# A change to a kernel

A Trainium2 kernel in raw Bass. Each change is traced through the code before it is run; then its result is given, and at the end why.

## The inputs

From the reference program:

~~~python
kernel_name = 'mk_adj_resnorm_d1_adj_r2_e5d22d'
_drawn_inputs = setup_inputs
def setup_inputs(seed: int=0):
    np.random.seed(seed)
    _w = jnp.asarray
    def _rec_inputs():
        import jax
        import jax.numpy as jnp
        _gk = jax.random.key(seed)
        x = 0.0002141 + 1 * jax.random.normal(jax.random.fold_in(_gk, 1), (128, 64, 384), jnp.float32)
        _a = jax.random.bernoulli(jax.random.fold_in(_gk, 2), 0.125, (128, 64, 64))
        _a = jnp.logical_or(_a, jnp.swapaxes(_a, -1, -2))
        _a = jnp.logical_or(_a, jnp.eye(64, dtype=bool))
        adj = _a.astype(jnp.int32)
        return (x, adj)
    x, adj = _rec_inputs()
    def _L0_gnn_setup():
        import jax, jax.numpy as jnp
        import numpy as np
        B, S, HID, DEP, DS, NTYPES = (8, 128, 384, 64, 384, 45)
        NEG = -1000000000.0
        key = jax.random.key(seed)
        ks = jax.random.split(key, 10)
        sc = lambda fan_in: 1.0 / np.sqrt(fan_in)
        return {'h': jax.random.normal(ks[0], (B, S, HID), dtype=jnp.float32), 'dep_type_matrix': jax.random.randint(ks[1], (B, S, S), 0, NTYPES), 'dep_emb_table': jax.random.normal(ks[2], (NTYPES, DEP), dtype=jnp.float32), 'W1_w': jax.random.normal(ks[3], (HID + DEP, DS), dtype=jnp.float32) * sc(HID + DEP), 'W1_b': jnp.zeros((DS,), dtype=jnp.float32), 'W2_w': jax.random.normal(ks[4], (HID + DEP, DS), dtype=jnp.float32) * sc(HID + DEP), 'W2_b': jnp.zeros((DS,), dtype=jnp.float32), 'gcn_w': jax.random.normal(ks[5], (HID, HID), dtype=jnp.float32) * sc(HID), 'gcn_b': jnp.zeros((HID,), dtype=jnp.float32), 'Wo_w': jax.random.normal(ks[6], (DS, HID), dtype=jnp.float32) * sc(DS), 'Wo_b': jnp.zeros((HID,), dtype=jnp.float32)}
    _L0_gnn_all = _L0_gnn_setup()
    _L0_gnn_in = {k: v for k, v in _L0_gnn_all.items() if k in ('dep_emb_table', 'W1_w', 'W1_b', 'W2_w', 'W2_b', 'gcn_w', 'gcn_b', 'Wo_w', 'Wo_b')}
    del _L0_gnn_all
    return {'x': x, 'adj': adj, 'L0_gnn_dep_emb_table': _L0_gnn_in['dep_emb_table'], 'L0_gnn_W1_w': _L0_gnn_in['W1_w'], 'L0_gnn_W1_b': _L0_gnn_in['W1_b'], 'L0_gnn_W2_w': _L0_gnn_in['W2_w'], 'L0_gnn_W2_b': _L0_gnn_in['W2_b'], 'L0_gnn_gcn_w': _L0_gnn_in['gcn_w'], 'L0_gnn_gcn_b': _L0_gnn_in['gcn_b'], 'L0_gnn_Wo_w': _L0_gnn_in['Wo_w'], 'L0_gnn_Wo_b': _L0_gnn_in['Wo_b']}
def setup_inputs(seed=0):
    import zlib
    import numpy as np
    out = dict(_drawn_inputs(seed))
    spreads = {'L0_gnn_W1_b': (0.0, 0.1),
     'L0_gnn_W2_b': (0.0, 0.1),
     'L0_gnn_gcn_b': (0.0, 0.1),
     'L0_gnn_Wo_b': (0.0, 0.1)}
    factors = {}
    for name, (base, spread) in spreads.items():
        noise = np.random.default_rng([zlib.crc32(name.encode()), seed]).standard_normal(out[name].shape)
        drawn = base * np.exp(spread * noise) if base else spread * noise
        out[name] = jnp.asarray(drawn.astype(out[name].dtype))
    for name, factor in factors.items():
        out[name] = (out[name] * factor).astype(out[name].dtype)
    return out
~~~

## The kernel

This version passes the check below. Parts that the changes do not touch are left out, as marked.

~~~python
from contextlib import ExitStack
import concourse.bass as bass
from concourse import mybir
F32 = mybir.dt.float32
F32R = mybir.dt.float32r
I32 = mybir.dt.int32
ALU = mybir.AluOpType
ACT = mybir.ActivationFunctionType
AX_X = mybir.AxisListType.X
AX_XY = mybir.AxisListType.XY
P = 128
NEG = 1.0e9
EPS = 1e-5
WARM_UP = 3
def gnn_layernorm_kernel(nc, x, x_t, adj, adj_t, edge, biases, w1_t, w2_t, gcn_w, wo_w, wo_b, out):
    HID, TOKENS = x_t.shape
    NODES = adj.shape[2]
    EDIM, NTYPES = edge.shape[0], edge.shape[1] - 2 * HID
    C = HID // P
    PAIRS = 4
    GT = PAIRS * P
    GROUPS = TOKENS // GT
    HALVES = PAIRS // 2
    HW = HID + 2
    MIX = PAIRS * NODES
    LAST = GROUPS - 1
# ... lines 27 to 36 left out
    with ExitStack() as ctx:
        def sb(name, shape, dt=F32):
            return ctx.enter_context(nc.sbuf_tensor(name, shape, dt))
        def sem(name):
            return ctx.enter_context(nc.semaphore(name))
# ... lines 42 to 71 left out
        srow = sb("srow", [P, PAIRS])
        rel = sb("rel", [P, PAIRS, NODES])
        nmax = sb("nmax", [P, PAIRS])
        prob = sb("prob", [P, PAIRS, NODES])
# ... lines 76 to 78 left out
        weights = sb("weights", [P, PAIRS, NODES])
        at_sb = sb("at_sb", [P, MIX])
        hs_sb = sb("hs_sb", [P, C, GT])
        hs_hi = sb("hs_hi", [P, C, GT], F32R)
# ... lines 83 to 94 left out
        general = sb("general", [1, 1], I32)
        kinds = sb("kinds", [P, NTYPES], I32)
        ones = sb("ones", [P, 1])
        c1_all = sb("c1_all", [P, C, NTYPES])
        c2_all = sb("c2_all", [P, C, NTYPES])
        c12_all = sb("c12_all", [P, C, NTYPES])
        u_all = sb("u_all", [P, C, NTYPES])
        r_all = sb("r_all", [P, C, NTYPES])
        k_all = sb("k_all", [P, NTYPES])
        xu_sb = sb("xu_sb", [P, NTYPES])
        xr_sb = sb("xr_sb", [P, NTYPES])
        onehot = sb("onehot", [P, NODES, NTYPES])
        pick_u = sb("pick_u", [P, NODES])
        pick_r = sb("pick_r", [P, P])
        edges = sb("edges", [P, NODES])
        banks = ctx.enter_context(nc.psum_tensor("banks", [P, 8, 512], F32))
        bank = [banks[:, i, :] for i in range(8)]
        PROJ_BANK = [bank[4], bank[2], bank[3]]
        MIX_BANK = ((6, 6, 4), (7, 7, 5))
        VALUE_BANK = bank[1:5]
        score = bank[0]
        M_BANK = bank[5:8]
        PROJ0_BANK = bank[5:8]
        PROJ1_BANK = [bank[5], bank[2], bank[3]]
        C_BANK = bank[3], bank[4]
        edge_loaded = [sem(f"edge_loaded{i}") for i in range(2)]
        emb_ready = sem("emb_ready")
        bias_loaded = sem("bias_loaded")
        w12_loaded = [sem(f"w12_loaded{c}") for c in range(C)]
        gcn_loaded = sem("gcn_loaded")
        wob_loaded = sem("wob_loaded")
        wo_loaded = sem("wo_loaded")
        xt0_loaded = sem("xt0_loaded")
        xt_loaded = [sem(f"xt_loaded{i}") for i in range(2)]
        x_loaded = [sem(f"x_loaded{i}") for i in range(2)]
        adj_loaded = [sem(f"adj_loaded{i}") for i in range(2)]
        stored = [sem(f"stored{i}") for i in range(2)]
        max_zero = sem("max_zero")
        adjmax = sem("adjmax")
        rowmax_ready = sem("rowmax_ready")
        rowmax_mm = sem("rowmax_mm")
        allmax_ready = sem("allmax_ready")
        general_ready = sem("general_ready")
        ident_zero = sem("ident_zero")
        ident_ready = sem("ident_ready")
        warm_zero = sem("warm_zero")
        ones_ready = sem("ones_ready")
# ... lines 142 to 160 left out
        proj_mm = sem("proj_mm")
        gt_ready = sem("gt_ready")
        score_mm = sem("score_mm")
        value_mm = sem("value_mm")
        hg_ready = sem("hg_ready")
        srow_ready = sem("srow_ready")
        masked = sem("masked")
        expd = sem("expd")
        normed = sem("normed")
        turn_mm = sem("turn_mm")
        at_ready = sem("at_ready")
        mix_begun = sem("mix_begun")
        mix_mm = sem("mix_mm")
        hsr = sem("hsr")
        hshi = sem("hshi")
        hslo = sem("hslo")
        out_mm = sem("out_mm")
        added = sem("added")
        statd = sem("statd")
        aggrd = sem("aggrd")
# ... lines 181 to 214 left out
        def is_general(eng):
            eng.wait_ge(general_ready, 1)
            return eng.value_load(general[0:1, 0:1], min_val=0, max_val=1) > 0
        def f32(ap):
            return ap.bitcast(F32)
        def out_bank(g, q):
            if static(g, LAST - 2) and HALVES <= q:
                return bank[q - 1]
            if static(g, LAST - 1):
                return bank[(3, 1, 2, 3)[q]]
            if static(g, LAST):
                return bank[q + 1]
            return bank[(5, 6, 7, 1)[q]]
        def column(g, q):
            return q + PAIRS * max(g - (LAST - 2), 0) if isinstance(g, int) else q
        def x_home(g, slot):
            if static(g, LAST):
                return xt_sb[:, 0].rearrange("p c t -> p (c t)").rearrange("p (q d) -> p q d", d=HID)
            return x_sb[:, slot]
        def y_home(g, slot):
            if static(g, LAST):
                return xt_sb[:, 1].rearrange("p c t -> p (c t)").rearrange("p (q d) -> p q d", d=HID)
            return y_sb[:, slot]
        def hs_home(g):
            return (xt_hi[:, 0], xt_lo[:, 0]) if static(g, LAST - 1) else (hs_hi, hs_lo)
        def run(eng, body):
            body(0, 0)
            body(1, 1)
            with eng.Fori(0, (GROUPS - 4) // 2) as i:
                body(2 * i + 2, 0)
                body(2 * i + 3, 1)
            body(LAST - 1, 0)
            body(LAST, 1)
        def static(g, n):
            return isinstance(g, int) and g == n
        def before(g, n):
            return not isinstance(g, int) or g < n
        def half(g, slot):
            return g // 2 if isinstance(g, int) else (g - slot) // 2
        STORES = [HALVES * (GROUPS // 2), HALVES * (GROUPS // 2 - 1) + PAIRS]
        block = ctx.enter_context(nc.Block())
        @block.sync
        def _(sp):
            def load_adj(g, slot):
                for e in range(2):
                    sp.dma_start(adj_sb[e * NODES:(e + 1) * NODES, slot], adj_rows[g][e]).then_inc(adj_loaded[slot], 16)
# ... lines 261 to 274 left out
            def body(g, par):
                if before(g, GROUPS - 2):
                    sp.wait_ge(score_mm, g + 1)
                    sp.wait_ge(xlo, g + 1)
                    sp.dma_start(xt_sb[:, par], xt_cols[g + 2]).then_inc(xt_loaded[par], 16)
                    sp.wait_ge(masked, 3 * (g + 1))
                    sp.wait_ge(adjmax, g + 1)
                    load_adj(g + 2, par)
                if not static(g, 0):
                    if before(g, LAST - 1):
                        sp.wait_ge(added, PAIRS * g)
                        sp.dma_start(x_sb[:, 1 - par], x_rows[g + 1]).then_inc(x_loaded[1 - par], 16)
                    elif static(g, LAST - 1):
                        sp.wait_ge(score_mm, g + 1)
                        sp.wait_ge(xlo, g + 1)
                        sp.dma_start(x_home(LAST, 1), x_rows[LAST]).then_inc(x_loaded[1], 16)
                    for h in range(HALVES):
                        qs = slice(2 * h, 2 * h + 2)
                        if static(g, LAST - 1) and h == 1:
                            continue
                        if static(g, LAST):
                            if h == 0:
                                sp.wait_ge(y_end, 1)
                                sp.dma_start(out_rows[g - 2][:, 2:4], y_sb[:, par, 2:4]).then_inc(stored[par], 16)
                            sp.wait_ge(y_end, h + 2)
                        else:
                            sp.wait_ge(y_ready, HALVES * (g - 1) + h + 1)
                        sp.dma_start(out_rows[g - 1][:, qs], y_sb[:, 1 - par, qs]).then_inc(stored[1 - par], 16)
            sp.dma_start(x_sb[:, 1], x_rows[1]).then_inc(x_loaded[1], 16)
            run(sp, body)
            for q in range(PAIRS):
                if q < PAIRS - 1:
                    sp.wait_ge(y_end, q + 4)
                else:
                    sp.wait_ge(y_ready, HALVES * (LAST - 1))
                sp.dma_start(out_rows[LAST][:, q], y_home(LAST, 1)[:, q]).then_inc(stored[1], 16)
# ... lines 311 to 321 left out
                    sp.wait_ge(pair_y_ready, n + 1)
                    sp.dma_start(out_pair[n], y_sb[:, 0, 0, :]).then_inc(pair_stored, 16)
                sp.wait_ge(pair_stored, 1 + 16 * (TOKENS // P))
        @block.tensor
        def _(pe):
            def three(acc, a_hi, a_lo, b_hi, b_lo, first, last):
                pe.matmul(acc, a_hi, b_hi, start=first, stop=False)
                pe.matmul(acc, a_hi, b_lo, start=False, stop=False)
                return pe.matmul(acc, a_lo, b_hi, start=False, stop=last)
            def proj(g, par, into=PROJ_BANK):
                if not (static(g, 0) or static(g, 1)):
                    pe.wait_ge(hg_ready, PAIRS * (g + 1))
                for f in range(C):
                    if static(g, 1) and 0 < f:
                        pe.wait_ge(hg_ready, PAIRS + f + 1)
                    fs = slice(f * P, (f + 1) * P)
                    for c in range(C):
                        mm = three(into[f][:, 0:GT], m_hi[:, c, fs], m_lo[:, c, fs],
                                   xt_hi[:, par, c, :], xt_lo[:, par, c, :], c == 0, c == C - 1)
                    mm.then_inc(proj_mm, 1)
            def score_stage(g, par):
                pe.wait_ge(gt_ready, C * (g + 1))
                for n in range(PAIRS):
                    for c in range(C):
                        for e in range(2):
                            q, h = HALVES * e + n // 2, n % 2
                            ts = slice(q * P + h * NODES, q * P + (h + 1) * NODES)
                            mm = pe.matmul(score[e * NODES:(e + 1) * NODES, n * NODES:(n + 1) * NODES],
                                           gt_sb[:, c, ts], xt_sb[:, par, c, ts], start=(c == 0), stop=(c == C - 1))
                mm.then_inc(score_mm, 1)
            def value(g, par, q):
                if static(g, 0):
                    if q == 0:
                        pe.wait_ge(xt0_lo, 1)
                    elif q == 2:
                        pe.wait_ge(xlo, 1)
                elif q == 0:
                    pe.wait_ge(xlo, g + 1)
                    if static(g, 1):
                        pe.wait_ge(hg_ready, PAIRS)
                    elif not static(g, 2):
                        pe.wait_ge(added, PAIRS * (g - 2))
                elif q == 3 and not static(g, 1):
                    pe.wait_ge(hshi, C * (g - 1))
                ts = slice(q * P, (q + 1) * P)
                for c in range(C):
                    if static(g, 0) and q == 0:
                        pe.wait_ge(gcn_lo_ready, C + c + 1)
                    mm = three(VALUE_BANK[q][:, 0:HW], xt_hi[:, par, c, ts], xt_lo[:, par, c, ts],
                               gcn_hi[:, c, :], gcn_lo[:, c, :], c == 0, c == C - 1)
                mm.then_inc(value_mm, 1)
            def turned(q):
                at = q % HALVES * P + q // HALVES * NODES
                return slice(at, at + NODES)
            def turn(g):
                pe.wait_ge(normed, 2 * (g + 1))
                for v in range(HALVES):
                    mm = pe.transpose(score[:, v * P:(v + 1) * P],
                                      weights[:, 2 * v:2 * v + 2, :].rearrange("p h n -> p (h n)"), ident[:])
                mm.then_inc(turn_mm, 1)
            def mix(g, par):
                pe.wait_ge(at_ready, g + 1)
                pe.wait_ge(hg_ready, PAIRS * (g + 1))
                if not static(g, LAST):
                    pe.wait_ge(gt_ready, C * (g + 1) + 1)
                    if not static(g, 0):
                        pe.wait_ge(added, PAIRS * (g - 1) + (2 if static(g, LAST - 1) else 3))
                pe.sem_inc(mix_begun, 1)
                def pass_of(*streams):
                    for q in range(PAIRS):
                        for f, h in streams:
                            at = MIX * (f % 2)
                            rows = slice(h * NODES, (h + 1) * NODES)
                            for e in range(2):
                                mm = pe.matmul(
                                    bank[MIX_BANK[h][f]][e * NODES:(e + 1) * NODES, at + q * NODES:at + (q + 1) * NODES],
                                    hg_sb[rows, par, q, f * P + e * NODES:f * P + (e + 1) * NODES],
                                    at_sb[rows, turned(q)], start=True, stop=True)
                    return mm
                pass_of((0, 1), (2, 0))
                pass_of((1, 1), (0, 0))
                pass_of((2, 1), (1, 0)).then_inc(mix_mm, 1)
            def out_high(g, q, c):
                ts = slice(q * P, (q + 1) * P)
                acc = out_bank(g, q)[:, 0:HID]
                pe.matmul(acc, hs_home(g)[0][:, c, ts], wo_hi[:, c, :], start=(c == 0), stop=False)
                pe.matmul(acc, hs_home(g)[0][:, c, ts], wo_lo[:, c, :], start=False, stop=False)
            def out_low(g, q, c):
                ts = slice(q * P, (q + 1) * P)
                mm = pe.matmul(out_bank(g, q)[:, 0:HID], hs_home(g)[1][:, c, ts], wo_hi[:, c, :],
                               start=False, stop=(c == C - 1))
                if c == C - 1:
                    mm.then_inc(out_mm, 1)
            def warm(n):
                for _ in range(n):
                    pe.matmul(VALUE_BANK[0][:, 0:HID], attn[:, 0, :], attn[:, 0:C, :].rearrange("p q n -> p (q n)"),
                              start=True, stop=True)
# ... lines 419 to 423 left out
            for c in range(C):
                for n, w, emb in ((0, w1e_sb, emb1_sb), (1, w2e_sb, emb2_sb)):
                    mm = pe.matmul(C_BANK[n][:, c:c + 1], w[:, c * P:(c + 1) * P], emb[:, 1:2], start=True, stop=True)
            mm.then_inc(c_mm, 1)
            for c in range(C):
                pe.wait_ge(w12_loaded[c], 32)
                if c == 0:
                    pe.wait_ge(c2_ready, 1)
                for d in range(C):
                    mm = pe.matmul(M_BANK[d][:, 0:HID + 1], w1t_sb[:, c, d * P:(d + 1) * P], w2t_sb[:, c, :],
                                   start=(c == 0), stop=(c == C - 1))
                    if c == C - 1:
                        mm.then_inc(m_mm, 1)
            def r_stage(d):
                for c in range(C):
                    pe.matmul(score[:, d:d + 1], w2t_sb[:, c, d * P:(d + 1) * P], c1_sb[:, c:c + 1],
                              start=(c == 0), stop=(c == C - 1))
            pe.wait_ge(c1_ready, 1)
            r_stage(0)
            r_stage(1)
            value(0, 0, 0)
            r_stage(2)
            pe.wait_ge(ones_ready, 1)
            pe.wait_ge(c12_sb_ready, 1)
            pe.matmul(score[:, C:2 * C], ones[:].to_broadcast([P, P]), c12_sb[:],
                      start=True, stop=True).then_inc(rk_mm, 1)
            value(0, 0, 1)
            pe.wait_ge(m_lo_ready, C)
            pe.wait_ge(xlo, 1)
            proj(0, 0, PROJ0_BANK)
            value(0, 0, 2)
            value(0, 0, 3)
            def out(g, qs):
                for q in qs:
                    if q == 0 and not static(g, LAST - 1):
                        pe.wait_ge(hslo, C * (g + 1))
                    if static(g, LAST - 2) and q == 2:
                        pe.wait_ge(hg_ready, PAIRS * LAST + 1)
                    elif static(g, LAST - 1) and 0 < q:
                        pe.wait_ge(added, PAIRS * (g - 1) + q + 2)
                    elif q == PAIRS - 1 and before(g, LAST - 2):
                        pe.wait_ge(hg_ready, PAIRS * (g + 2) + 1)
                    for c in range(C):
                        if static(g, LAST - 1) and q == 0:
                            pe.wait_ge(hshi, C * LAST if c == 0 else C * g + c + 1)
                        out_high(g, q, c)
                        if static(g, LAST - 1) and q == 0:
                            pe.wait_ge(hslo, C * g + c + 1)
                        out_low(g, q, c)
            def out_last(g):
                for c in range(C):
                    pe.wait_ge(hshi, C * g + c + 1)
                    for q in range(2):
                        if c == 0:
                            pe.wait_ge(added, PAIRS * (g - 1) + q + 2)
                        out_high(g, q, c)
                    pe.wait_ge(hslo, C * g + c + 1)
                    for q in range(2):
                        out_low(g, q, c)
                pe.wait_ge(added, PAIRS * g)
                for q in range(2, PAIRS):
                    for c in range(C):
                        out_high(g, q, c)
                        out_low(g, q, c)
            def body(g, par):
                if not static(g, 0):
                    mix(g - 1, 1 - par)
                score_stage(g, par)
                if static(g, LAST):
                    out(g - 2, (2, 3))
                    out(g - 1, (0, 1))
                    turn(g)
                    out(g - 1, (2,))
                    mix(g, par)
                    out(g - 1, (3,))
                    return
                for q in range(PAIRS):
                    value(g + 1, 1 - par, q)
                if static(g, 0):
                    pe.wait_ge(ident_ready, 1)
                else:
                    if static(g, 1):
                        pe.wait_ge(wo_lo_ready, 1)
                    out(g - 1, range(2 if static(g, LAST - 1) else PAIRS))
                turn(g)
                proj(g + 1, 1 - par, PROJ1_BANK if static(g, 0) else PROJ_BANK)
            run(pe, body)
            out_last(LAST)
            pe.wait_ge(rowmax_ready, 1)
            pe.wait_ge(at_ready, GROUPS)
            pe.transpose(score[0:1, 0:P], row_max[:], ident[:]).then_inc(rowmax_mm, 1)
            with pe.If(is_general(pe)):
                for slot in range(2):
                    pe.wait_ge(stored[slot], 1 + 16 * STORES[slot])
                for n, w, emb in ((0, w1e_sb, emb1_sb), (1, w2e_sb, emb2_sb)):
                    for c in range(C):
                        mm = pe.matmul(bank[1 + n][:, c * NTYPES:(c + 1) * NTYPES], w[:, c * P:(c + 1) * P], emb,
                                       start=True, stop=True)
                mm.then_inc(c_all_mm, 1)
                pe.wait_ge(c_all_ready, 1)
                pe.wait_ge(c12_ready, 1)
                for n, (w, c_all) in enumerate(((w1t_sb, c2_all), (w2t_sb, c1_all))):
                    for f in range(C):
                        for c in range(C):
                            pe.matmul(bank[3 + n][:, f * NTYPES:(f + 1) * NTYPES], w[:, c, f * P:(f + 1) * P],
                                      c_all[:, c, :], start=(c == 0), stop=(c == C - 1))
                for c in range(C):
                    mm = pe.matmul(bank[5][:, 0:NTYPES], ones[:].to_broadcast([P, P]), c12_all[:, c, :],
                                   start=(c == 0), stop=(c == C - 1))
                mm.then_inc(tables_mm, 1)
                pe.wait_ge(tables_ready, 1)
                with pe.Fori(0, TOKENS // P) as n:
# ... lines 536 to 542 left out
                    for acc, table in ((bank[2][:, 0:HID], gcn_sb), (bank[3][:, 0:NTYPES], u_all),
                                       (bank[4][:, 0:NTYPES], r_all)):
                        for c in range(C):
                            mm = pe.matmul(acc, xt_sb[:, 0, c, 0:P], table[:, c, :],
                                           start=(c == 0), stop=(c == C - 1))
                    mm.then_inc(pair_x_mm, 1)
                    pe.wait_ge(pair_x_ready, n + 1)
                    for c in range(C):
                        pe.matmul(score[:, 0:P], gt_sb[:, c, 0:P], xt_sb[:, 0, c, 0:P], start=(c == 0), stop=False)
                    pe.wait_ge(pair_pick, 6 * n + 3)
                    pe.matmul(score[:, 0:P], pick_r[:], ident[:], start=False, stop=True).then_inc(pair_score_mm, 1)
                    pe.wait_ge(pair_attn, n + 1)
                    pe.transpose(score[:, P:2 * P], attn[:, 0, :], ident[:]).then_inc(pair_turn_mm, 1)
                    pe.wait_ge(pair_at_ready, n + 1)
                    for f in range(C):
                        mm = pe.matmul(bank[5][:, f * P:(f + 1) * P], hg_sb[:, 0, 0, f * P:(f + 1) * P],
                                       at_sb[:, 0:P], start=True, stop=True)
                    mm.then_inc(pair_mix_mm, 1)
                    pe.wait_ge(pair_hs_ready, n + 1)
                    for c in range(C):
                        mm = pe.matmul(bank[6][:, 0:HID], hs_sb[:, c, 0:P], wo_sb[:, c, :],
                                       start=(c == 0), stop=(c == C - 1))
                    mm.then_inc(pair_out_mm, 1)
        @block.scalar
        def _(act):
# ... lines 568 to 572 left out
            def split_x(g, slot):
                act.wait_ge(xt_loaded[slot], 16 * (half(g, slot) + 1))
                act.copy(xt_hi[:, slot], xt_sb[:, slot]).then_inc(xhi, 1)
            def project_out(g, of=PROJ_BANK):
                for f in range(C):
                    act.wait_ge(proj_mm, C * g + f + 1)
                    act.activation(gt_sb[:, f, :], of[f][:, 0:GT], ACT.Identity,
                                   bias=r_sb[:, f:f + 1]).then_inc(gt_ready, 1)
            def row_terms(g, slot):
                act.wait_ge(hg_ready, PAIRS * (g + 1))
                for e in range(2):
                    for h in range(2):
                        at, of = slice(e * NODES, (e + 1) * NODES), slice(h * NODES, (h + 1) * NODES)
                        a = act.activation(srow[at, h:PAIRS:2], hg_sb[of, slot, HALVES * e:HALVES * (e + 1), HID], ACT.Identity,
                                           bias=k_sb[of, 0:1])
                a.then_inc(srow_ready, 1)
            def normalise_last(g, slot, n, pairs):
                act.wait_ge(nmr_ready, n)
                for q in pairs:
                    at = column(g, q)
                    a = act.activation(y_home(g, slot)[:, q, :], y_home(g, slot)[:, q, :], ACT.Identity,
                                       bias=nmr[:, at:at + 1], scale=rstd[:, at:at + 1])
                a.then_inc(y_end, 1)
            act.wait_ge(xt0_loaded, 16)
            act.copy(xt_hi[:, 0, :, 0:GT // 2], xt_sb[:, 0, :, 0:GT // 2]).then_inc(xt0_hi, 1)
            act.wait_ge(gcn_loaded, 16)
            for c in range(C):
                act.copy(gcn_hi[:, c, 0:HID], gcn_sb[:, c, :]).then_inc(gcn_hi_ready, 1)
            for d in range(C):
                act.wait_ge(m_mm, d + 1)
                act.copy(gcn_hi[:, d, HID:HW],
                         M_BANK[d][:, HID:HID + 1].to_broadcast([P, 2])).then_inc(gcn_hi_ready, 1)
            act.wait_ge(xt_loaded[0], 16)
            act.copy(xt_hi[:, 0, :, GT // 2:GT], xt_sb[:, 0, :, GT // 2:GT]).then_inc(xhi, 1)
            for d in range(C):
                act.wait_ge(gcn_lo_ready, C + d + 1)
                act.copy(m_hi[:, d, :], M_BANK[d][:, 0:HID]).then_inc(m_hi_ready, 1)
            split_x(1, 1)
            act.wait_ge(wo_loaded, 16)
            act.copy(wo_hi[:], wo_sb[:]).then_inc(wo_hi_ready, 1)
            act.wait_ge(rk_ready, 2)
            act.wait_ge(bias_loaded, 16)
            project_out(0, PROJ0_BANK)
            row_terms(0, 0)
            def mixed(f):
                at, b0, b1 = MIX * (f % 2), MIX_BANK[0][f], MIX_BANK[1][f]
                halves = banks[:, b0:b1 + 1, at:at + MIX]
                return halves.rearrange("p h (q n) -> p h q n", n=NODES)
            def by_graph(row):
                return row.rearrange("p (q h n) -> p h q n", h=2, n=NODES)
            def weigh(g):
                act.wait_ge(masked, 3 * (g + 1))
                for q in range(PAIRS):
                    a = act.activation(prob[:, q, :], rel[:, q, :], ACT.Exp, bias=nmax[:, q:q + 1],
                                       accum_out=psum_row[:, q:q + 1])
                a.then_inc(expd, 1)
            def hidden(g):
                act.wait_ge(mix_mm, g + 1)
                for f in range(C):
                    act.activation(by_graph(hs_sb[:, f, :]), mixed(f), ACT.Relu,
                                   bias=gb_sb[:, f:f + 1]).then_inc(hsr, 1)
                    act.activation(by_graph(hs_home(g)[0][:, f, :]), mixed(f), ACT.Relu,
                                   bias=gb_sb[:, f:f + 1]).then_inc(hshi, 1)
            def body(g, par):
                if not static(g, 0):
                    hidden(g - 1)
                weigh(g)
                if before(g, LAST - 1):
                    split_x(g + 2, par)
                if before(g, LAST):
                    row_terms(g + 1, 1 - par)
                act.wait_ge(turn_mm, g + 1)
                act.copy(at_sb[:], score[:, 0:MIX]).then_inc(at_ready, 1)
                if before(g, LAST):
                    project_out(g + 1, PROJ1_BANK if static(g, 0) else PROJ_BANK)
                else:
                    hidden(g)
            run(act, body)
            normalise_last(LAST - 2, 1, 1, (2, 3))
            normalise_last(LAST - 1, 0, 2, (0, 1))
            normalise_last(LAST - 1, 0, 3, (2, 3))
            for q in range(PAIRS - 1):
                normalise_last(LAST, 1, q + 4, (q,))
            with act.If(is_general(act)):
                with act.Fori(0, TOKENS // P) as n:
                    act.wait_ge(pair_rel, 5 * (n + 1))
                    act.activation(prob[:, 0, :], rel[:, 0, :], ACT.Exp, bias=nmax[:, 0:1],
                                   accum_out=psum_row[:, 0:1]).then_inc(pair_exp, 1)
                    act.wait_ge(pair_turn_mm, n + 1)
                    act.copy(at_sb[:, 0:P], score[:, P:2 * P]).then_inc(pair_at_ready, 1)
                    act.wait_ge(pair_mix_mm, n + 1)
                    for f in range(C):
                        a = act.activation(hs_sb[:, f, 0:P], bank[5][:, f * P:(f + 1) * P], ACT.Relu,
                                           bias=gb_sb[:, f:f + 1])
                    a.then_inc(pair_hs_ready, 1)
        @block.vector
        def _(dve):
            def value_out(g, slot, q):
                dve.wait_ge(value_mm, PAIRS * g + q + 1)
                dve.tensor_copy(hg_sb[:, slot, q, :], VALUE_BANK[q][:, 0:HID + 1]).then_inc(hg_ready, 1)
            def add_x(g, slot, q):
                if q == 0:
                    dve.wait_ge(xb, g + 1)
                    if not static(g, LAST):
                        dve.wait_ge(stored[slot], 1 + 16 * HALVES * half(g, slot))
                dve.wait_ge(out_mm, PAIRS * g + q + 1)
                dve.tensor_tensor(y_home(g, slot)[:, q, :], out_bank(g, q)[:, 0:HID], x_home(g, slot)[:, q, :],
                                  ALU.add).then_inc(added, 1)
            def statistics(g, slot, q):
                dve.wait_ge(added, PAIRS * g + q + 1)
                dve.bn_stats(stats[:, q, :], y_home(g, slot)[:, q, :]).then_inc(statd, 1)
            def residual(g, slot, q):
                add_x(g, slot, q)
                statistics(g, slot, q)
            def moments(g, pairs):
                for q in pairs:
                    a = dve.bn_aggr(mv[:, column(g, q), :], stats[:, q, :])
                a.then_inc(aggrd, 1)
            def normalise(g, slot, n, pairs):
                dve.wait_ge(rstd_ready, HALVES * g + n)
                for q in pairs:
                    at = column(g, q)
                    a = dve.tensor_scalar(y_home(g, slot)[:, q, :], y_home(g, slot)[:, q, :], mv[:, at, 0:1], rstd[:, at:at + 1],
                                          ALU.subtract, ALU.mult)
                a.then_inc(y_ready, 1)
# ... lines 698 to 730 left out
            value_out(0, 0, 1)
            dve.wait_ge(rk_mm, 1)
            dve.tensor_copy(r_sb[:], score[:, 0:C]).then_inc(rk_ready, 1)
            dve.tensor_reduce(k_sb[:], score[:, C:2 * C], AX_X, ALU.add).then_inc(rk_ready, 1)
            dve.wait_ge(wo_hi_ready, 1)
            dve.tensor_tensor(wo_lo[:], wo_sb[:], f32(wo_hi[:]), ALU.subtract).then_inc(wo_lo_ready, 1)
            for q in range(2, PAIRS):
                value_out(0, 0, q)
            def most(slot):
                dve.tensor_tensor(adj_max[:], adj_max[:], adj_sb[:, slot], ALU.max).then_inc(adjmax, 1)
            def low_half(g, chunks):
                for f in chunks:
                    dve.wait_ge(hsr, C * g + f + 1)
                    dve.wait_ge(hshi, C * g + f + 1)
                    dve.tensor_tensor(hs_home(g)[1][:, f, :], hs_sb[:, f, :], f32(hs_home(g)[0][:, f, :]),
                                      ALU.subtract).then_inc(hslo, 1)
            def body(g, par):
                dve.wait_ge(score_mm, g + 1)
                dve.wait_ge(negm, g + 1)
                dve.wait_ge(srow_ready, g + 1)
                for q in range(PAIRS):
                    a = dve.scalar_tensor_tensor(rel[:, q, :], score[:, q * NODES:(q + 1) * NODES],
                                                 srow[:, q:q + 1], adj_sb[:, par, q, :], ALU.add, ALU.mult)
                a.then_inc(masked, 1)
                dve.wait_ge(masked, 3 * g + 1)
                dve.tensor_tensor(rel[:], rel[:], neg_sb[:, par], ALU.add).then_inc(masked, 1)
                dve.wait_ge(masked, 3 * g + 2)
                dve.tensor_reduce(nmax[:], rel[:], AX_X, ALU.max, negate=True).then_inc(masked, 1)
                if static(g, LAST):
                    low_half(g - 1, range(C))
                    add_x(g - 2, par, 2)
                elif static(g, 0):
                    value_out(1, 1, 0)
                    value_out(1, 1, 1)
                else:
                    value_out(g + 1, 1 - par, 0)
                    low_half(g - 1, range(C))
                    value_out(g + 1, 1 - par, 1)
                dve.wait_ge(expd, g + 1)
                dve.reciprocal(rsum[:], psum_row[:]).then_inc(normed, 1)
                dve.wait_ge(normed, 2 * g + 1)
                dve.tensor_tensor(weights[:], prob[:], rsum[:].rearrange("p (q o) -> p q o", o=1)
                                  .to_broadcast([P, PAIRS, NODES]), ALU.mult).then_inc(normed, 1)
                if static(g, LAST):
# ... lines 775 to 793 left out
                    moments(g - 1, (2, 3))
                    return
                value_out(g + 1, 1 - par, 2)
                value_out(g + 1, 1 - par, 3)
                if static(g, 0):
                    dve.wait_ge(max_zero, 1)
                    most(par)
                    return
                whole = before(g, LAST - 1)
                residual(g - 1, 1 - par, 0)
# ... lines 804 to 811 left out
                most(par)
                moments(g - 1, (2, 3) if whole else (0, 1))
                normalise(g - 1, 1 - par, 1, (0, 1))
                if whole:
# ... lines 816 to 821 left out
            dve.wait_ge(rowmax_mm, 1)
            dve.tensor_reduce(all_max[:], score[0:1, 0:P], AX_X, ALU.max).then_inc(allmax_ready, 1)
            dve.wait_ge(allmax_ready, 1)
            dve.tensor_scalar(general[:], all_max[:], 1.0, None, ALU.is_gt).then_inc(general_ready, 1)
            normalise(LAST, 1, PAIRS, (PAIRS - 1,))
            with dve.If(is_general(dve)):
# ... lines 828 to 845 left out
                def spread(row):
                    return row.rearrange("p (o t) -> p o t", o=1).to_broadcast([P, NODES, NTYPES])
                with dve.Fori(0, TOKENS // P) as n:
                    dve.wait_ge(pair_x_mm, n + 1)
# ... lines 850 to 855 left out
                    for side, row in ((1, xr_sb), (0, xu_sb)):
                        done = 6 * n + (0 if side else 3)
                        if not side:
                            dve.wait_ge(pair_pick, done)
                        dve.tensor_tensor(onehot[:], adj_sb[:, side, 0, :].rearrange("p (m o) -> p m o", o=1)
# ... lines 861 to 866 left out
                        if side:
                            for h in range(2):
                                ps = slice(h * NODES, (h + 1) * NODES)
                                a = dve.tensor_reduce(pick_r[ps, ps], onehot[ps], AX_X, ALU.add)
                        else:
                            a = dve.tensor_reduce(pick_u[:], onehot[:], AX_X, ALU.add)
                        a.then_inc(pair_pick, 1)
                    dve.wait_ge(pair_score_mm, n + 1)
                    dve.wait_ge(pair_pick, 6 * (n + 1))
                    for h in range(2):
                        ps = slice(h * NODES, (h + 1) * NODES)
                        a = dve.tensor_tensor(rel[ps, 0, :], score[ps, ps], pick_u[ps], ALU.add)
                    a.then_inc(pair_rel, 1)
                    dve.tensor_scalar(edges[:], adj_sb[:, 0, 0, :], 0, None, ALU.not_equal).then_inc(pair_rel, 1)
                    dve.wait_ge(pair_rel, 5 * n + 2)
                    dve.tensor_scalar(neg_sb[:, 0, 0, :], edges[:], NEG, -NEG, ALU.mult, ALU.add)
                    dve.tensor_tensor(rel[:, 0, :], rel[:, 0, :], edges[:], ALU.mult).then_inc(pair_rel, 1)
                    dve.wait_ge(pair_rel, 5 * n + 3)
                    dve.tensor_tensor(rel[:, 0, :], rel[:, 0, :], neg_sb[:, 0, 0, :], ALU.add).then_inc(pair_rel, 1)
                    dve.wait_ge(pair_rel, 5 * n + 4)
                    dve.tensor_reduce(nmax[:, 0:1], rel[:, 0, :], AX_X, ALU.max, negate=True).then_inc(pair_rel, 1)
                    dve.wait_ge(pair_exp, n + 1)
                    dve.reciprocal(rsum[:, 0:1], psum_row[:, 0:1]).then_inc(pair_rsum, 1)
# ... lines 890 to 910 left out
        def _(pool):
            def split_x(g, slot):
                pool.wait_ge(xhi, g + 1)
                pool.tensor_tensor(xt_lo[:, slot], xt_sb[:, slot], f32(xt_hi[:, slot]),
                                   ALU.subtract).then_inc(xlo, 1)
            def mask(g, slot):
                pool.tensor_scalar(neg_sb[:, slot], adj_sb[:, slot], NEG, -NEG, ALU.mult, ALU.add).then_inc(negm, 1)
            def bias_x(g, slot):
                pool.wait_ge(x_loaded[slot], 16 * (half(g, slot) + 1))
                pool.tensor_tensor(x_home(g, slot), x_home(g, slot),
                                   wob_sb[:].rearrange("p (o n) -> p o n", o=1).to_broadcast([P, PAIRS, HID]),
                                   ALU.add).then_inc(xb, 1)
            def inverse_std(g, part, qs):
                n = HALVES * g + part + 1
                qs = slice(column(g, qs.start), column(g, qs.start) + qs.stop - qs.start)
                pool.wait_ge(aggrd, n)
                pool.tensor_tensor(veps[:, qs], mv[:, qs, 1], eps_sb[:, qs], ALU.add).then_inc(veps_ready, 1)
                pool.wait_ge(veps_ready, n)
                pool.tensor_tensor(rstd[:, qs], veps[:, qs], mhalf[:, qs], ALU.pow).then_inc(rstd_ready, 1)
            def shift(g, part, pairs):
                pool.wait_ge(rstd_ready, HALVES * g + part + 1)
                for q in pairs:
                    at = column(g, q)
                    a = pool.tensor_scalar(nmr[:, at:at + 1], mv[:, at, 0:1], rstd[:, at:at + 1], -1.0, ALU.mult, ALU.mult)
                a.then_inc(nmr_ready, 1)
# ... lines 936 to 940 left out
            pool.affine_select(out=ident[:], in_=ident[:], compare_op=ALU.not_equal, fill=1.0, base=0,
                               pattern=[[-1, P]], channel_multiplier=1).then_inc(ident_ready, 1)
            pool.wait_ge(adj_loaded[0], 32)
            mask(0, 0)
# ... lines 945 to 947 left out
            def body(g, par):
                if static(g, LAST):
                    inverse_std(g - 2, 1, slice(2, 4))
                    shift(g - 2, 1, (2, 3))
                    for h in range(HALVES):
                        inverse_std(g - 1, h, slice(2 * h, 2 * h + 2))
                        shift(g - 1, h, (2 * h, 2 * h + 1))
                    return
                pool.wait_ge(normed, 2 * (g + 1))
                pool.wait_ge(adj_loaded[1 - par], 32 * (half(g + 1, 1 - par) + 1))
                bias_x(g, par)
                mask(g + 1, 1 - par)
                if before(g, LAST - 1):
                    split_x(g + 2, par)
                else:
                    bias_x(LAST, 1)
                if not static(g, 0):
                    inverse_std(g - 1, 0, slice(0, 2))
                    if before(g, LAST - 1):
                        inverse_std(g - 1, 1, slice(2, 4))
# ... lines 968 to 978 left out
def kernel(x, adj, L0_gnn_dep_emb_table, L0_gnn_W1_w, L0_gnn_W1_b, L0_gnn_W2_w, L0_gnn_W2_b,
# ... lines 980 to 986 left out
    def columns(b):
        return np.asarray(b).reshape(-1, P).T
    laid_out = {
        "x": x,
# ... lines 991 to 1003 left out
    for name, a in laid_out.items():
        a = np.ascontiguousarray(a)
        arrays[f"in_{name}_dram"] = a
        args.append(nc.dram_tensor(f"in_{name}_dram", a.shape, mybir.dt.from_np(a.dtype), kind="ExternalInput").ap())
    out = nc.dram_tensor("out_0_dram", x.shape, F32, kind="ExternalOutput").ap()
    gnn_layernorm_kernel(nc, *args, out)
    result = run_bass_kernel_spmd(nc, [arrays], core_ids=[0])
    return result.results[0]["out_0_dram"]
~~~

## The check

Each version is built for the chip and then run in the instruction-level simulator with its race detector on. The run must end, and the outputs must be finite and agree with the reference within bounds. A version can fail by a data race, a semaphore race, a deadlock, NaN or inf, wrong values, a read of memory that it has not written, or a refusal by the build. The simulator fills memory that was never written with NaN and refuses most reads of bytes that still belong to an earlier tile.

## Change 1, to the kernel above

~~~diff
--- before.py
+++ after.py
@@ -113,6 +113,8 @@
         MIX_BANK = ((6, 6, 4), (7, 7, 5))
         VALUE_BANK = bank[1:5]
         score = bank[0]
+        SCORE_BANK = bank[0], bank[1], bank[2], bank[0]
+        TURN_BANK = bank[5]
         M_BANK = bank[5:8]
         PROJ0_BANK = bank[5:8]
         PROJ1_BANK = [bank[5], bank[2], bank[3]]
@@ -340,15 +342,25 @@
                                    xt_hi[:, par, c, :], xt_lo[:, par, c, :], c == 0, c == C - 1)
                     mm.then_inc(proj_mm, 1)
             def score_stage(g, par):
-                pe.wait_ge(gt_ready, C * (g + 1))
-                for n in range(PAIRS):
-                    for c in range(C):
+                def graphs(n, blocks):
+                    for c in blocks:
                         for e in range(2):
                             q, h = HALVES * e + n // 2, n % 2
                             ts = slice(q * P + h * NODES, q * P + (h + 1) * NODES)
-                            mm = pe.matmul(score[e * NODES:(e + 1) * NODES, n * NODES:(n + 1) * NODES],
+                            mm = pe.matmul(SCORE_BANK[n][e * NODES:(e + 1) * NODES, n * NODES:(n + 1) * NODES],
                                            gt_sb[:, c, ts], xt_sb[:, par, c, ts], start=(c == 0), stop=(c == C - 1))
-                mm.then_inc(score_mm, 1)
+                    return mm
+                if static(g, LAST):
+                    pe.wait_ge(added, PAIRS * (g - 2))
+                elif not (static(g, 0) or static(g, 1)):
+                    pe.wait_ge(added, PAIRS * (g - 1))
+                pe.wait_ge(gt_ready, C * g + 2)
+                for n in range(PAIRS - 1):
+                    graphs(n, (0, 1))
+                pe.wait_ge(gt_ready, C * (g + 1))
+                for n in range(PAIRS - 1):
+                    graphs(n, (2,))
+                graphs(PAIRS - 1, range(C)).then_inc(score_mm, 1)
             def value(g, par, q):
                 if static(g, 0):
                     if q == 0:
@@ -356,6 +368,7 @@
                     elif q == 2:
                         pe.wait_ge(xlo, 1)
                 elif q == 0:
+                    pe.wait_ge(masked, 3 * g - 2)
                     pe.wait_ge(xlo, g + 1)
                     if static(g, 1):
                         pe.wait_ge(hg_ready, PAIRS)
@@ -375,8 +388,14 @@
                 return slice(at, at + NODES)
             def turn(g):
                 pe.wait_ge(normed, 2 * (g + 1))
+                if static(g, 0):
+                    pe.wait_ge(gt_ready, C + 1)
+                elif static(g, LAST):
+                    pe.wait_ge(hshi, C * g)
+                else:
+                    pe.wait_ge(added, PAIRS * (g - 1) + 1)
                 for v in range(HALVES):
-                    mm = pe.transpose(score[:, v * P:(v + 1) * P],
+                    mm = pe.transpose(TURN_BANK[:, v * P:(v + 1) * P],
                                       weights[:, 2 * v:2 * v + 2, :].rearrange("p h n -> p (h n)"), ident[:])
                 mm.then_inc(turn_mm, 1)
             def mix(g, par):
@@ -458,6 +477,7 @@
                     if q == 0 and not static(g, LAST - 1):
                         pe.wait_ge(hslo, C * (g + 1))
                     if static(g, LAST - 2) and q == 2:
+                        pe.wait_ge(masked, 3 * LAST + 1)
                         pe.wait_ge(hg_ready, PAIRS * LAST + 1)
                     elif static(g, LAST - 1) and 0 < q:
                         pe.wait_ge(added, PAIRS * (g - 1) + q + 2)
@@ -486,9 +506,13 @@
                         out_high(g, q, c)
                         out_low(g, q, c)
             def body(g, par):
+                if static(g, 1):
+                    pe.wait_ge(ident_ready, 1)
+                if not static(g, 0):
+                    turn(g - 1)
+                score_stage(g, par)
                 if not static(g, 0):
                     mix(g - 1, 1 - par)
-                score_stage(g, par)
                 if static(g, LAST):
                     out(g - 2, (2, 3))
                     out(g - 1, (0, 1))
@@ -499,13 +523,10 @@
                     return
                 for q in range(PAIRS):
                     value(g + 1, 1 - par, q)
-                if static(g, 0):
-                    pe.wait_ge(ident_ready, 1)
-                else:
+                if not static(g, 0):
                     if static(g, 1):
                         pe.wait_ge(wo_lo_ready, 1)
                     out(g - 1, range(2 if static(g, LAST - 1) else PAIRS))
-                turn(g)
                 proj(g + 1, 1 - par, PROJ1_BANK if static(g, 0) else PROJ_BANK)
             run(pe, body)
             out_last(LAST)
@@ -633,19 +654,22 @@
                                    bias=gb_sb[:, f:f + 1]).then_inc(hsr, 1)
                     act.activation(by_graph(hs_home(g)[0][:, f, :]), mixed(f), ACT.Relu,
                                    bias=gb_sb[:, f:f + 1]).then_inc(hshi, 1)
+            def turned_out(g):
+                act.wait_ge(turn_mm, g + 1)
+                act.copy(at_sb[:], TURN_BANK[:, 0:MIX]).then_inc(at_ready, 1)
             def body(g, par):
                 if not static(g, 0):
+                    turned_out(g - 1)
                     hidden(g - 1)
                 weigh(g)
                 if before(g, LAST - 1):
                     split_x(g + 2, par)
                 if before(g, LAST):
                     row_terms(g + 1, 1 - par)
-                act.wait_ge(turn_mm, g + 1)
-                act.copy(at_sb[:], score[:, 0:MIX]).then_inc(at_ready, 1)
                 if before(g, LAST):
                     project_out(g + 1, PROJ1_BANK if static(g, 0) else PROJ_BANK)
                 else:
+                    turned_out(g)
                     hidden(g)
             run(act, body)
             normalise_last(LAST - 2, 1, 1, (2, 3))
@@ -749,7 +773,7 @@
                 dve.wait_ge(negm, g + 1)
                 dve.wait_ge(srow_ready, g + 1)
                 for q in range(PAIRS):
-                    a = dve.scalar_tensor_tensor(rel[:, q, :], score[:, q * NODES:(q + 1) * NODES],
+                    a = dve.scalar_tensor_tensor(rel[:, q, :], SCORE_BANK[q][:, q * NODES:(q + 1) * NODES],
                                                  srow[:, q:q + 1], adj_sb[:, par, q, :], ALU.add, ALU.mult)
                 a.then_inc(masked, 1)
                 dve.wait_ge(masked, 3 * g + 1)
~~~

### Trace

1. Hunks in order.
 - New names: `SCORE_BANK` = banks 0, 1, 2, 0, and `TURN_BANK` = bank 5.
 - `score_stage`: graph n goes to bank 0/1/2/0, columns 64n to 64n+63; chunks 0 and 1 start at `gt_ready` 3g+2; new `added` waits.
 - `value`: q 0 waits `masked` 3g-2.
 - `turn`: writes bank 5, with new waits.
 - `out`: group 13, q 2 waits `masked` 46.
 - PE body: `turn(g-1)`, `score(g)`, `mix(g-1)`; the old `turn(g)` leaves the body's end.
 - ACT: `turned_out(g-1)` moves to the start of body g, and for 15 before `hidden(15)`.
 - DVE: the mask step reads `SCORE_BANK[q]`.
 Constants: C=3, PAIRS=4, GROUPS=16, LAST=15, GT=512, MIX=256.

2. Accumulation flags. Graphs 0, 1, 2 stay open between chunk 1 and chunk 2. The Trainium skill says a first matmul clears the written-bits of its whole bank over the quadrants it writes. The open groups sit in banks 0, 1 and 2, and e=0 and e=1 occupy different quadrants. Graph 3 starts in bank 0 only after graph 0's `(2,)` pass, so it clears bits that nothing needs any more. Data of graph 0 stay.

3. Is bank 1 free at `score(g)`? Its earlier users are `value(g,0)` and `out(g-2,3)`.
 - Middle trip g=6: `added` 20 covers groups 0 to 4, so `out(4,3)` has been read. `gt_ready` 20 follows `proj(6)`, which waits `hg_ready` 28, so `value(6,0)` is evacuated.
 - g=15: `added` 52 covers group 12. Group 13 in body 14 runs only q 0 and 1, in banks 5 and 6.
 - g=1: `gt_ready` 5 needs projection f=1, which waits `hg_ready` 6, so values (1,0) and (1,1) are out. No output has used bank 1.
 - g=0: `gt_ready` 2 follows ACT's `rk_ready` 2, which DVE raises after `value_out(0, 0, 1)`. DVE is strict FIFO by the Trainium skill. `value_out(0,0,0)` is on an unprinted line, though increments counted by `hg_ready` put it first.

4. Bank 2 holds `PROJ_BANK[1]`. The wait 3g+2 is exactly the f=1 copy-out by ACT. The f=2 copy may still be running, but it reads bank 3 and writes `gt_sb[:, 2]`, which chunks 0 and 1 do not touch. Bank 0 held `score(g-1)`; `value(g)` in body g-1 waited `masked` 3g-2 = 3(g-1)+1, the last score read. Free.

5. Can anything write banks 0 to 2 while DVE masks? After `score(g)` PE runs `mix`, in banks 6, 7, 4, 5. Next is `value(g+1,0)`, whose wait is 3g+1: the count that follows the four mask reads. In body 15 there is no value; `out(13,2)` uses bank 1 and waits 46 = 3*15+1. `out(13,3)` follows it on PE in bank 2. The final row-max transpose in bank 0 comes later still.

6. Bank 5 before `turn`.
 - `turn(0)`: `PROJ1_BANK[0]`; `gt_ready` 4 is its copy-out.
 - `turn(6)`: `added` 21 is the read of `out(5,0)`, which itself came after `hidden(5)` through `hslo` 18.
 - `turn(14)`: `added` 53, the first of group 13, which body 14 does produce.
 - `turn(15)`: `hshi` 45 ends the read of f=2 of `mix(14)`; outputs of groups 14 and 15 use banks 1 to 4.
 After it, `mix(g)` writes bank 5 only past `at_ready` g+1, the copy from bank 5.

7. Does `mix` keep its protection in bank 4? For `mix(0)`, `value(1,3)` must be out, and of `hg_ready` `mix(0)` itself asks only 4. ACT's `turned_out(0)` comes after `row_terms(1,..)` in body 0, and that waits `hg_ready` 8; so `at_ready` 1 still implies it. For later groups, `gt_ready` 3(g+1)+1 covers projection f=0 in bank 4. `mix(15)`: `at_ready` 16 follows `hidden(14)` on ACT.

8. SBUF lifetimes after the move.
 - `weights`: DVE's write for g waits `expd` g+1; ACT's `weigh(g)` follows `turned_out(g-1)`, hence `turn_mm` g.
 - `prob` is rewritten after the same `turn_mm`, which implies `normed` 2g.
 - `at_sb`: `turn(g-1)` stands behind `mix(g-2)` on PE, whose matmuls complete in program order; moreover `hidden(g-2)` had waited `mix_mm`.
 - `gt_sb`: `proj(g+1)` still follows `score(g)` on PE.
 - `hg_sb`: `value(g+1)` still follows `mix(g-1)`, so the slot is free when DVE writes it.
 - `xt_sb` and `xt_hi` reloads hang on `score_mm`, which still follows value and projection of that group.

9. Who relied on `score_mm` g+1 meaning that `mix(g-1)` is done? DVE's next writes are `rel`, `nmax` and, after `value_mm`, `hg_sb`; none needs that. SP's reloads touch `xt_sb` and `adj_sb`, which mix does not read.

10. Deadlock, body 1: `turn(0)` wants `normed` 2 and `gt_ready` 4, both from body 0 of DVE and ACT. `score(1)` wants `gt_ready` 6. ACT's `hidden(0)` waits for `mix(0)`, which needs `at_ready` 1, given first. DVE masks after `score_mm` 2, so `value(2,0)` passes `masked` 4.
 Body 6: `score(6)` needs `added` 20, group 4, added in DVE body 5 from outputs of PE body 5.
 Body 15: `out(14,1)` needs `added` 55, which is `add_x(13,par,2)`, ahead of the `expd` wait on DVE; then `normed` 32 releases `turn(15)`. No cycle among the printed lines.

11. `mix_begun`: its only printed use is `pe.sem_inc(mix_begun, 1)`; a wait, if there is one, lies in lines left out. It now fires after `score(g+1)`, which needs all four adds of group g-1, where `mix` alone asked for three. If an unseen wait stands before the fourth add with value g+1, a cycle would form; if it stands after it or uses an earlier count, none does. Any deciding lines are omitted, so this stays a risk and not a finding.

12. Legality: `TURN_BANK[:, 0:MIX]` is 1 KiB in one bank and ACT may read PSUM. A score operand is one bank wide. The fp32 transpose writes fp32. `at_ready` counts 15 plus 1 = 16, as the tail's `GROUPS` wants.

13. Forecast: the printed lines give every new bank use an ordering. The riskiest new access is the score in bank 1, closed by `added` 4(g-1) with `gt_ready` 3g+2 before it, and by `masked` 3g+1 before the next value. The remaining doubt is whether a `mix_begun` wait is hidden, which could show as a hang. A pass is expected.

Verdict before the run: it passes the check (chance of passing: 72 in 100).

### Result

The version passed the check. It also gave the right result on a Trainium2 chip.

## Why change 1 passed

A near version failed with a data race:

~~~text
PsumBankConflict: PSUM bank conflict (core 0): PE WRITE(banks) and the earlier DVE READ(banks) both use PSUM bank 1, partitions 0-31, and nothing orders them: the earlier instruction is DVE instruction #481 and engine PE is only synchronized with DVE instructions through #473.
[cut]
~~~

From that version to this one:

~~~diff
--- before.py
+++ after.py
@@ -478,4 +478,5 @@
                         pe.wait_ge(hslo, C * (g + 1))
                     if static(g, LAST - 2) and q == 2:
+                        pe.wait_ge(masked, 3 * LAST + 1)
                         pe.wait_ge(hg_ready, PAIRS * LAST + 1)
                     elif static(g, LAST - 1) and 0 < q:
~~~

The easiest place to break is bank 1 in the last trip. `SCORE_BANK` now puts graph 1 of `score_stage(15)` there, and DVE's mask step reads it. After `mix(14)` PE runs `out(13, (2, 3))`, and `out_bank` gives q 2 `bank[q - 1]`, bank 1. Body 15 calls no `value`, so the general wait `pe.wait_ge(masked, 3 * g - 2)` does not run there.

`pe.wait_ge(masked, 3 * LAST + 1)` holds it: each DVE body raises `masked` by 3, so 45 stand after body 14, and 46 is the increment after the four mask reads of body 15.

The near version lacks only this line. Its latest remaining waits on DVE counts before that output, `added` 54 in `mix(14)` and `hg_ready` 61, are both met by DVE work before the mask of trip 15. The message reports a PE write and an earlier DVE read in bank 1, with PE synchronised only through #473 while the read is #481. The pair is `out(13, 2)` against graph 1's mask read of trip 15: the message gives no trip, but the later PE writes to bank 1, `out(14, 1)` and `out(15, 0)`, wait for `added` 55 and 58, which DVE raises after that read.

The deciding rule is in the Trainium skill's PSUM page and the message: two engines on one bank and quadrant need ordering. That page says the hardware does not arbitrate. The chip gave the right result for the passing version; no chip run of the near version is shown.

The trace in hindsight. Step 5 decided it: it named `out(13,2)` in bank 1 and its wait of 46. Step 3 closed the opposite direction.

Step 11 is false in general: "needs all four adds of group g-1, where `mix` alone asked for three". That holds for g from 1 to 13. For g=14, `score(15)` asks `added` 52, through group 12, while `mix(14)` asks 54; for g=0 neither waits on `added`.

Two steps pointed to left-out lines. Step 3 took the place of `value_out(0,0,0)` from the count, and step 11 left open whether there is a `mix_begun` wait. The pass settles that no such cycle occurs in the simulator, and the chip run also ended with the right result.

To carry over. When a PSUM result moves to banks that other stages share, list for every trip, the peeled last ones included, the next writer of each bank. Check that this writer waits for a count raised after the last read, since a wait placed in one stage does not cover a trip that skips that stage.
